# Shorter tail and retuned schedule in the MoE half of the gated cross-attention block: a two-part read of the last shared chunk, moved transposes and router steps, an early ScalarE Relu

A Trainium2 kernel in raw Bass, reviewed for correctness before it was run.

## The reference

~~~python
import numpy as np
import jax
import jax.numpy as jnp
def _softmax(x, axis=-1):
    return jax.nn.softmax(x, axis=axis)
def _gelu(x):
    return jax.nn.gelu(x, approximate=True)
def _silu(x):
    return jax.nn.silu(x)
def _sigmoid(x):
    return jax.nn.sigmoid(x)
def _layernorm(x, axis=-1, eps=1e-05):
    m = jnp.mean(x, axis=axis, keepdims=True)
    v = jnp.var(x, axis=axis, keepdims=True)
    return (x - m) / jnp.sqrt(v + eps)
def _scatter_add(tgt, idx, src, axis=0):
    return tgt.at[idx].add(src)
def _segment_sum(src, seg, n):
    return jax.ops.segment_sum(src, seg, n)
kernel_name = 'mk_flamingo_gated_d1_seqx_r4_d19e44'
def setup_inputs(seed: int=0):
    np.random.seed(seed)
    _w = jnp.asarray
    def _rec_inputs():
        import jax
        import jax.numpy as jnp
        _rk = jax.random.key(seed)
        x = 7.22e-05 + 1 * jax.random.normal(jax.random.fold_in(_rk, 1), (4, 512, 256), jnp.float32)
        _lenS = 512 - jax.random.randint(jax.random.fold_in(_rk, 7), (4,), 0, max(1, 512 // 4) + 1, jnp.int32)
        _lenS2 = 1024 - jax.random.randint(jax.random.fold_in(_rk, 8), (4,), 0, max(1, 1024 // 4) + 1, jnp.int32)
        _ctx_768P = jax.random.normal(jax.random.fold_in(_rk, 11), (4, 16, 192), jnp.float32)
        _ctx_768c = jax.random.dirichlet(jax.random.fold_in(_rk, 511), 0.3 * jnp.ones((16,), jnp.float32), (4, 1024))
        _ctx_768t = jnp.einsum('bsk,bkd->bsd', _ctx_768c, _ctx_768P)
        _ctx_768t = _ctx_768t * jax.lax.rsqrt(jnp.mean(jnp.square(_ctx_768t)) + 1e-12) * 0.953939
        ctx_768 = -0.000191848 + 0.999787 * (_ctx_768t + 0.3 * jax.random.normal(jax.random.fold_in(_rk, 611), (4, 1024, 192), jnp.float32))
        _g = jax.random.normal(jax.random.fold_in(_rk, 9001), (2, 1), jnp.float32)
        _g = jnp.sign(_g) * jnp.maximum(jnp.abs(_g), 1.0) + (_g == 0) * 1.0
        g_xattn = _g[0]
        g_ffn = _g[1]
        return (x, ctx_768, g_xattn, g_ffn)
    x, ctx_768, g_xattn, g_ffn = _rec_inputs()
    def _L0_xattn_setup():
        import jax, jax.numpy as jnp
        import numpy as np
        NUM_HEADS = 16
        CLAMP = 10000.0
        key = jax.random.key(seed)
        ks = jax.random.split(key, 8)
        B, Nq, Nkv, Cq, Ckv = (4, 512, 512, 256, 192)
        s_q = 1.0 / np.sqrt(Cq)
        s_kv = 1.0 / np.sqrt(Ckv)
        return {'query': jax.random.normal(ks[0], (B, Nq, Cq), jnp.float32), 'key_value': jax.random.normal(ks[1], (B, Nkv, Ckv), jnp.float32), 'Wq': jax.random.normal(ks[2], (Cq, Cq), jnp.float32) * s_q, 'bq': jnp.zeros((Cq,), jnp.float32), 'Wk': jax.random.normal(ks[3], (Ckv, Cq), jnp.float32) * s_kv, 'bk': jnp.zeros((Cq,), jnp.float32), 'Wv': jax.random.normal(ks[4], (Ckv, Cq), jnp.float32) * s_kv, 'bv': jnp.zeros((Cq,), jnp.float32), 'Wo': jax.random.normal(ks[5], (Cq, Cq), jnp.float32) * s_q, 'bo': jnp.zeros((Cq,), jnp.float32)}
    _L0_xattn_all = _L0_xattn_setup()
    _L0_xattn_in = {k: v for k, v in _L0_xattn_all.items() if k in ('Wq', 'bq', 'Wk', 'bk', 'Wv', 'bv', 'Wo', 'bo')}
    del _L0_xattn_all
    def _L0_ffn_setup():
        import jax, jax.numpy as jnp
        import numpy as np
        D, H, O, E, TOPK = (256, 1024, 256, 8, 2)
        B, S = (4, 256)
        key = jax.random.key(seed)
        ks = jax.random.split(key, 12)
        std = 0.02
        return {'hidden_states': jax.random.normal(ks[0], (B, S, D), dtype=jnp.float32), 'norm_weight': jnp.ones((D,), dtype=jnp.float32), 'router_w': jax.random.normal(ks[1], (E, D), dtype=jnp.float32) * std, 'sw1': jax.random.normal(ks[2], (D, H), dtype=jnp.float32) * (1.0 / np.sqrt(D)), 'sb1': jnp.zeros((H,), dtype=jnp.float32), 'sw2': jax.random.normal(ks[3], (H, O), dtype=jnp.float32) * (1.0 / np.sqrt(H)), 'sb2': jnp.zeros((O,), dtype=jnp.float32), 'ew1': jax.random.normal(ks[4], (E, D, H), dtype=jnp.float32) * (1.0 / np.sqrt(D)), 'eb1': jnp.zeros((E, H), dtype=jnp.float32), 'ew2': jax.random.normal(ks[5], (E, H, O), dtype=jnp.float32) * (1.0 / np.sqrt(H)), 'eb2': jnp.zeros((E, O), dtype=jnp.float32)}
    _L0_ffn_all = _L0_ffn_setup()
    _L0_ffn_in = {k: v for k, v in _L0_ffn_all.items() if k in ('norm_weight', 'router_w', 'sw1', 'sb1', 'sw2', 'sb2', 'ew1', 'eb1', 'ew2', 'eb2')}
    del _L0_ffn_all
    return {'x': x, 'ctx_768': ctx_768, 'g_xattn': g_xattn, 'g_ffn': g_ffn, 'L0_xattn_Wq': _L0_xattn_in['Wq'], 'L0_xattn_bq': _L0_xattn_in['bq'], 'L0_xattn_Wk': _L0_xattn_in['Wk'], 'L0_xattn_bk': _L0_xattn_in['bk'], 'L0_xattn_Wv': _L0_xattn_in['Wv'], 'L0_xattn_bv': _L0_xattn_in['bv'], 'L0_xattn_Wo': _L0_xattn_in['Wo'], 'L0_xattn_bo': _L0_xattn_in['bo'], 'L0_ffn_norm_weight': _L0_ffn_in['norm_weight'], 'L0_ffn_router_w': _L0_ffn_in['router_w'], 'L0_ffn_sw1': _L0_ffn_in['sw1'], 'L0_ffn_sb1': _L0_ffn_in['sb1'], 'L0_ffn_sw2': _L0_ffn_in['sw2'], 'L0_ffn_sb2': _L0_ffn_in['sb2'], 'L0_ffn_ew1': _L0_ffn_in['ew1'], 'L0_ffn_eb1': _L0_ffn_in['eb1'], 'L0_ffn_ew2': _L0_ffn_in['ew2'], 'L0_ffn_eb2': _L0_ffn_in['eb2']}
def reference(x, ctx_768, g_xattn, g_ffn, L0_xattn_Wq, L0_xattn_bq, L0_xattn_Wk, L0_xattn_bk, L0_xattn_Wv, L0_xattn_bv, L0_xattn_Wo, L0_xattn_bo, L0_ffn_norm_weight, L0_ffn_router_w, L0_ffn_sw1, L0_ffn_sb1, L0_ffn_sw2, L0_ffn_sb2, L0_ffn_ew1, L0_ffn_eb1, L0_ffn_ew2, L0_ffn_eb2):
    import jax
    import jax.numpy as jnp
    def _L0_xattn_ref(query, key_value, Wq, bq, Wk, bk, Wv, bv, Wo, bo):
        import jax, jax.numpy as jnp
        import numpy as np
        NUM_HEADS = 16
        CLAMP = 10000.0
        B, Nq, Cq = query.shape
        Nkv = key_value.shape[1]
        H = NUM_HEADS
        D = Cq // H
        scale = D ** (-0.5)
        q = (query @ Wq + bq).reshape(B, Nq, H, D).transpose(0, 2, 1, 3)
        k = (key_value @ Wk + bk).reshape(B, Nkv, H, D).transpose(0, 2, 1, 3)
        v = (key_value @ Wv + bv).reshape(B, Nkv, H, D).transpose(0, 2, 1, 3)
        attn = jnp.einsum('bhqd,bhkd->bhqk', q, k) * scale
        attn = jnp.clip(attn, -CLAMP, CLAMP)
        attn = jax.nn.softmax(attn, axis=-1)
        attn = jnp.where(jnp.any(jnp.isnan(attn)), jnp.asarray(1.0 / Nkv, attn.dtype), attn)
        x = jnp.einsum('bhqk,bhkd->bqhd', attn, v).reshape(B, Nq, Cq)
        return x @ Wo + bo
    def _L0_ffn_ref(hidden_states, norm_weight, router_w, sw1, sb1, sw2, sb2, ew1, eb1, ew2, eb2):
        import jax, jax.numpy as jnp
        import numpy as np
        D, H, O, E, TOPK = (256, 1024, 256, 8, 2)
        B, S = (4, 256)
        b, s, d = hidden_states.shape
        var = jnp.mean(jnp.square(hidden_states), axis=-1, keepdims=True)
        normed = hidden_states * jax.lax.rsqrt(var + 1e-08) * norm_weight
        shared = jnp.maximum(normed @ sw1 + sb1, 0.0) @ sw2 + sb2
        flat = normed.reshape(-1, d)
        T = flat.shape[0]
        probs = jax.nn.sigmoid(flat @ router_w.T)
        scores, idx = jax.lax.top_k(probs, TOPK)
        w = scores / (jnp.sum(scores, axis=-1, keepdims=True) + 1e-06)
        comb = jnp.zeros((T, E), dtype=flat.dtype)
        comb = comb.at[jnp.arange(T)[:, None], idx].add(w)
        h = jnp.maximum(jnp.einsum('td,edh->teh', flat, ew1) + eb1[None, :, :], 0.0)
        eo = jnp.einsum('teh,eho->teo', h, ew2) + eb2[None, :, :]
        routed = jnp.einsum('teo,te->to', eo, comb)
        return shared + routed.reshape(b, s, -1)
    x = x + jnp.tanh(g_xattn[0]) * _L0_xattn_ref(_layernorm(x, axis=-1), ctx_768, L0_xattn_Wq, L0_xattn_bq, L0_xattn_Wk, L0_xattn_bk, L0_xattn_Wv, L0_xattn_bv, L0_xattn_Wo, L0_xattn_bo)
    x = x + jnp.tanh(g_ffn[0]) * _L0_ffn_ref(_layernorm(x, axis=-1), L0_ffn_norm_weight, L0_ffn_router_w, L0_ffn_sw1, L0_ffn_sb1, L0_ffn_sw2, L0_ffn_sb2, L0_ffn_ew1, L0_ffn_eb1, L0_ffn_ew2, L0_ffn_eb2)
    return x
_drawn_inputs = setup_inputs
def setup_inputs(seed=0):
    import zlib
    import numpy as np
    out = dict(_drawn_inputs(seed))
    spreads = {'L0_xattn_bq': (0.0, 0.1),
     'L0_xattn_bk': (0.0, 0.1),
     'L0_xattn_bv': (0.0, 0.1),
     'L0_xattn_bo': (0.0, 0.1),
     'L0_ffn_norm_weight': (1.0, 0.2),
     'L0_ffn_sb1': (0.0, 0.1),
     'L0_ffn_sb2': (0.0, 0.1),
     'L0_ffn_eb1': (0.0, 0.1),
     'L0_ffn_eb2': (0.0, 0.1)}
    factors = {}
    for name, (base, spread) in spreads.items():
        noise = np.random.default_rng([zlib.crc32(name.encode()), seed]).standard_normal(out[name].shape)
        drawn = base * np.exp(spread * noise) if base else spread * noise
        out[name] = jnp.asarray(drawn.astype(out[name].dtype))
    for name, factor in factors.items():
        out[name] = (out[name] * factor).astype(out[name].dtype)
    return out
~~~

## The kernel before

This version passed the check below.

Parts that the change does not touch are left out, as marked.

~~~python
from contextlib import ExitStack
import concourse.bass as bass
from concourse import mybir
ALU = mybir.AluOpType
ACT = mybir.ActivationFunctionType
AX = mybir.AxisListType
F32 = mybir.dt.float32
F32R = mybir.dt.float32r
BF16 = mybir.dt.bfloat16
I32 = mybir.dt.int32
U32 = mybir.dt.uint32
P = 128
LN_EPS, RMS_EPS, TOP_EPS = 1e-5, 1e-8, 1e-6
Z_LOW, Z_HIGH = -88.7, 16.635533
CLAMP = 10000.0
LOGIT_SAFE, SUM_SAFE = 40.0, 1e10
ORDER = "FFHFFFHFFHFFFHFFHFFHF"
COMBINE_E = [14,15,16,17,18,19,20,21]
AHEAD = 5
def flamingo_block(nc, x, ctx_kv, g_xattn, g_ffn, wq, bq, wk, bk, wv, bv, wo, bo,
                   norm_w, router_w, sw1, sb1, sw2, sb2, ew1, eb1, ew2, eb2, out):
    B, NQ, D = x.shape
    _, NK, CK = ctx_kv.shape
    E, _, H = ew1.shape
    HEADS, DH, BLK = 16, 16, 32
    PH = P // DH
    SCALE = float(DH) ** -0.5
    QT = NQ // P
    T = B * QT
    KT = NK // P
    KD = D // P
    CH = CK // 2
    HM = H // P
    GROUPS = HEADS // 4
    CHUNK = 2 * P
    SHARED = B * NQ // CHUNK
    FULL, HALF, MAIN = ORDER.count("F"), ORDER.count("H"), len(ORDER)
    SLOTS = ((2 * B * NQ - E) // P + E) // 2
    LISTED = HALF + SLOTS
    CAP = B * NQ + CHUNK
    S, F, HF = "shared", "routed, two tiles of tokens", "routed, one tile of tokens"
    ROUTED = [(F if kind == "F" else HF, ORDER[:r].count(kind)) for r, kind in enumerate(ORDER)]
    CHUNKS = [(S, c) for c in range(AHEAD)] + ROUTED + [(S, c) for c in range(AHEAD, SHARED)]
    LATE = SLOTS - FULL
    SETS = MAIN + 2
    def set_of(i):
        kind, c = CHUNKS[i]
        return (0 if c < AHEAD else SETS - 1) if kind == S else i - AHEAD + 1
    def one_tile(i):
        return CHUNKS[i][0] == HF
    def tiles_of(i):
        return 1 if one_tile(i) else 2
    def listed(s):
        kind, j = ROUTED[s - 1]
        return j if kind == HF else HALF + j
    def relus(f):
        return sum(not one_tile(k // 4) or k % 4 >= 2 for k in range(f + 1))
    def last_of(s):
        return max(i for i in range(len(CHUNKS)) if set_of(i) == s)
    PASSES = ((0, 0), (0, 1), (1, 0))
    ROWS = len(PASSES) * DH
    DEEP = 5
    W_K, W_V, W_Q, W_O = range(4)
# ... lines 64 to 66 left out
    k_rows = nc.dram_tensor("k_rows", (B, 2, D, NK), F32).ap()
    q_rows = nc.dram_tensor("q_rows", (B, 2, D, NQ), F32).ap()
    slot_x = nc.dram_tensor("slot_x", (E * CAP, D + 1), F32).ap()
    y_tok = nc.dram_tensor("y_tok", (2 * B * NQ + CHUNK, D), F32).ap()
    y_late = nc.dram_tensor("y_late", (2 * B * NQ + CHUNK, D), F32).ap()
    maxima = nc.dram_tensor("maxima", (B, HEADS // 2, P, 2 * NQ), F32).ap()
    b1_cols = nc.dram_tensor("b1_cols", (E + 1, P, HM), F32).ap()
    with ExitStack() as top:
        def sem(name):
            return top.enter_context(nc.semaphore(name))
        def sb(name, shape, dt=F32, scope=top):
            return scope.enter_context(nc.sbuf_tensor(name, shape, dt))
        x_sb = sb("x_sb", [P, T, D])
        normed = sb("normed", [P, T, D + 1])
        wo_p = [sb(f"wo_p{i}", [P, KD, D], F32R) for i in range(2)]
        ident = sb("ident", [P, P])
        before = sb("before", [P, P])
        ones = sb("ones", [P, P])
        bo_bc = sb("bo_bc", [P, D])
        tanh_g = sb("tanh_g", [P, 2])
        g_bc = sb("g_bc", [P, 2])
        rw_t = sb("rw_t", [P, KD, E])
        iota_e = sb("iota_e", [P, E])
        iota_s = sb("iota_s", [P, LISTED])
        stat6 = sb("stat6", [P, QT, 6])
        mv = sb("mv", [P, 2, QT, 2])
        rs = sb("rs", [P, 2, QT])
        ra = sb("ra", [P, QT])
        rt = sb("rt", [P, QT])
        ms = sb("ms", [P, QT])
        half_neg = sb("half_neg", [P, QT])
        z_all = sb("z_all", [P, T, 2])
        e_all = sb("e_all", [P, 2, T])
        r_all = sb("r_all", [P, 2, T])
        dest = sb("dest", [P, 2, T], U32)
        flag = sb("flag", [1, 1], I32)
        one = ExitStack()
        k_stack = sb("k_stack", [P, HEADS // 2, NK], F32R, one)
        q_stack = sb("q_stack", [P, HEADS // 2, NQ], F32R, one)
        zero_t = sb("zero_t", [P, 4 * D], F32, one)
        v_sb = [sb(f"v{n}", [P, KT, HEADS, DH + 1], F32, one) for n in range(B)]
        qkv = ExitStack()
        ctx_raw = [sb(f"ctx_raw{i}", [P, KT, CK], F32, qkv) for i in range(2)]
        ctx_p = [sb(f"ctx_p{i}", [CH, 2, NK], F32R, qkv) for i in range(2)]
        rows = ExitStack()
        bias_rows = sb("bias_rows", [P, P], F32, rows)
        b1_all = sb("b1_all", [P, E + 1, HM], F32, rows)
# ... lines 114 to 222 left out
        sc = [top.enter_context(nc.psum_tensor(f"sc{i}", [P, 2, 512], F32)) for i in range(3)]
        pv = top.enter_context(nc.psum_tensor("pv", [P, 512], F32))
        mb = top.enter_context(nc.psum_tensor("mb", [P, 512], F32))
# ... lines 226 to 282 left out
        raw2_in = [sem(f"raw2_in{i}") for i in range(2)]
        biases_in = [sem(f"biases_in{i}") for i in range(3)]
        w1_hi = sem("w1_hi")
        w1_lo = sem("w1_lo")
# ... lines 287 to 291 left out
        h_split = sem("h_split")
        y_done = sem("y_done")
        y_read = sem("y_read")
        y_out = [sem(f"y_out{i}") for i in range(2)]
        gathered = [sem(f"gathered{i}") for i in range(4)]
        combined = sem("combined")
        zeros_out = sem("zeros_out")
        late_zero = sem("late_zero")
        late_in = sem("late_in")
        late_hi = sem("late_hi")
        late_w1 = sem("late_w1")
        late_w2 = sem("late_w2")
        late_turned = sem("late_turned")
        late_x = sem("late_x")
        late_h = sem("late_h")
        late_relu = sem("late_relu")
        late_split = sem("late_split")
        late_y = sem("late_y")
        late_result = sem("late_result")
        late_out = sem("late_out")
        late_back = sem("late_back")
        late_combined = sem("late_combined")
        stored = sem("stored")
        TX, TC, Q, K, V, N = range(6)
        PREP = []
        for n in range(B):
            PREP += [(n, TC, i) for i in range(4)]
            if n:
                PREP += [(n - 1, Q, m) for m in range(KD)]
            PREP += [(n, K, i) for i in range(KD)]
            if n:
                PREP += [(n - 1, N, 2)]
            if n < B - 1:
                PREP += [(n, K, 2), (n, K, 3), (n, N, 0), (n, V, 0), (n, V, 1), (n, N, 1),
                         (n, TX, 0), (n, V, 2), (n, TX, 1), (n, V, 3)]
            else:
                PREP += [(n, K, 2), (n, K, 3), (n, N, 0), (n, TX, 0), (n, TX, 1), (n, N, 1),
                         (n, V, 0), (n, Q, 0), (n, Q, 1), (n, V, 1), (n, N, 2), (n, V, 2), (n, V, 3)]
        FILLS = len(PREP)
        LN_AT, STATS_AT = (K, 2), (V, 3)
        STAGED = [(n, kind, j) for n, kind, j in PREP if kind in (Q, K)]
        STAGES = len(STAGED)
        BY_ACT = (TX, TC, Q, K)
# ... lines 335 to 341 left out
        def stores(i, before_chunk):
            return sum(tiles_of(k) for k, (kind, _) in enumerate(CHUNKS) if kind != S and k % 2 == i and k < before_chunk)
        def prep_bank(f):
            f %= 8
            return sc[f // 2][:, f % 2, :] if f < 6 else pv[:, :] if f == 6 else mb[:, :]
        def last_in(u):
            return max(f for f in range(FILLS) if f % 8 // 2 == u)
        def norm_staged(n, which):
            return [STAGED.index((n, Q, m) if which == 2 else (n, K, 2 * which + m)) for m in range(KD)]
        def norm_of(s):
            n, kind, j = STAGED[s]
            return at(n, N, 2 if kind == Q else j // 2)
        WO, TN, LOGITS, PLACES = range(4)
        POST = ((WO, 0), (WO, 1), (TN, 0), (TN, 1), (LOGITS, 0), (PLACES, 0))
        NORM_BEFORE = POST.index((TN, 0))
        WS = GROUPS * KT
        POST_AT = [2, 9, 17, 20, 24, 28]
        NORM_AT = 13
        X, EIGHTHS = "x", 8
        LAST_AT = [3, 4, 16, 16, 17, 19]
        ZEROS_AT, LAST_NORM, SLOTS_AT = 10, 12, (20, 22)
        COMBINE_AT = [EIGHTHS * (AHEAD + MAIN) + k for k in COMBINE_E]
        def turn_at(i):
            return 5 if i == AHEAD - 1 else 4 if one_tile(i) else 3
        MB = [(X, 0)]
        for at_e in range(len(CHUNKS) * EIGHTHS):
            MB += [(B - 1, i) for i, when in enumerate(LAST_AT) if when == at_e]
            if at_e % EIGHTHS == turn_at(at_e // EIGHTHS) and at_e // EIGHTHS + 1 < len(CHUNKS):
                MB += [(X, at_e // EIGHTHS + 1)]
        SPLIT_W1, SPLIT_W2 = (B * WS - 12, B * WS - 11), (B * WS - 7, B * WS - 6)
        FIRST_X = (B - 1) * len(POST) + 1
        def mb_bank(k):
            return mb[:, :] if k <= FIRST_X or (k - FIRST_X) % 2 == 0 else sc[2][:, 1, :]
        def result_bank(i):
            return pv[:, :] if i % 2 == 0 else sc[2][:, 0, :]
        def mb_count(what):
            return (B - 1) * len(POST) + MB.index(what) + 1
        STACK = 4 * len(PASSES) * 16
        def post_slot(b, s):
            return POST_AT.index(s) if b > 0 and s in POST_AT else None
        def after(n, kind, t):
            i = POST.index((kind, t))
            return n * len(POST) + i + 1 if n < B - 1 else mb_count((n, i))
        CHECKS = HEADS * B + P * (B + 2)
        STEPS = ("h0 h1 h2 h3 r0 r1 r2 r3".split(), "h0 h1 r0 h2 r1 h3 r2 r3".split())
        def first_at(i):
            return 4 if CHUNKS[i][0] == S else 0
        def hbank(f):
            return sc[f % 4 // 2][:, f % 2, :]
# ... lines 391 to 398 left out
        def _(sp):
# ... lines 400 to 403 left out
            load(w_raw[0:CH, W_V, :].rearrange("p (k n) -> p k n", k=2), wv.rearrange("(k p) n -> p k n", p=CH), loaded_w)
            load(x_sb[:, 0:QT, :], x_t[0], loaded_x[0])
            load(w_raw[:, W_Q, :].rearrange("p (k n) -> p k n", k=KD), wq.rearrange("(k p) n -> p k n", p=P), loaded_w)
            load(ctx_raw[1][:, :, :], ctx_t[1], loaded_ctx[1])
            for n in range(1, B):
                load(x_sb[:, n * QT:(n + 1) * QT, :], x_t[n], loaded_x[n])
            wo_rows = wo.rearrange("(k g j d) n -> g j d k n", k=KD, g=2, j=4)
            for j in range(4):
# ... lines 412 to 500 left out
            def load_biases(s):
# ... lines 502 to 506 left out
                if s >= 3:
                    sp.wait_ge(relu_done, relus(HM // 2 * last_of(s - 3) + HM // 2 - 1))
                    sp.wait_ge(y_read, last_of(s - 3) + 1)
                sp.dma_start(b1_sb[s % 3][:, :], c1).then_inc(biases_in[s % 3], 16)
                sp.dma_start(b2_sb[s % 3][:, :], c2.to_broadcast([P, D])).then_inc(biases_in[s % 3], 16)
            def load_slot(j):
                at, tiles = listed(j + 1), tiles_of(AHEAD + j)
                row = sp.value_load(slot_row[0:1, at:at + 1], min_val=0, max_val=E * CAP - CHUNK)
                if j >= 2:
                    sp.wait_ge(post_read, mb_count((X, AHEAD + j - 2)))
                sp.dma_start(x_in[j % 2][:, 0:tiles, :],
                             slot_x[bass.ds(row, P * tiles), :].rearrange("(t p) d -> p t d", p=P)
# ... lines 519 to 546 left out
            for i in range(2):
                sp.wait_ge(y_out[i], 16 * stores(i, len(CHUNKS)))
            for k in range(4):
                for c in range(2):
# ... lines 551 to 554 left out
            with sp.If(used > FULL):
                sp.wait_ge(y_read, len(CHUNKS))
                for k in range(LATE):
                    j = HALF + FULL + k
# ... lines 559 to 562 left out
                    load(w1_raw[0], ew1[bass.ds(e, 1)].rearrange("e d h -> (e d) h").rearrange("(k p) h -> p k h", p=P), late_in)
                    load(w2_raw[0], ew2[bass.ds(e, 1)].rearrange("e h d -> (e h) d").rearrange("(k p) d -> p k d", p=P), late_in)
                    load(b1_sb[0][:, :], b1_cols[1:E + 1][bass.ds(e, 1)].rearrange("e p m -> (e p) m"), late_in)
                    load(b2_sb[0][:, :], eb2[bass.ds(e, 1), :].to_broadcast([P, D]), late_in)
                    load(x_in[0][:, :, :], slot_x[bass.ds(row, CHUNK), :].rearrange("(t p) d -> p t d", p=P), late_in)
                sp.wait_ge(late_out, 32 * LATE)
                sp.wait_ge(combined, T)
                for c in range(2):
                    load(y_all[c][:, :, :], y_late[c * B * NQ:(c + 1) * B * NQ].rearrange("(t p) d -> p t d", p=P), late_back)
                for t in range(T):
                    sp.wait_ge(late_combined, t + 1)
                    load(out_t[t // QT, t % QT], x_sb[:, t, :], stored)
            with sp.Else():
                for t in range(T):
                    sp.wait_ge(combined, t + 1)
                    if t >= 2 * AHEAD:
                        sp.wait_ge(y_read, AHEAD + MAIN + (t // 2 - AHEAD) + 1)
                    sp.dma_start(out_t[t // QT, t % QT], x_sb[:, t, :]).then_inc(stored, 16)
            sp.wait_ge(stored, 16 * T)
        @block.gpsimd
        def _(pool):
            count = [0]
            def step(ins):
                count[0] += 1
                ins.then_inc(pool_step, 1)
                pool.wait_ge(pool_step, count[0])
            def rsqrt(which, src, eps):
                step(nc.gpsimd.tensor_scalar(ra[:, :], src, eps, None, ALU.add))
                step(nc.gpsimd.tensor_tensor(rs[:, which, :], ra[:, :], half_neg[:, :], ALU.pow))
                step(nc.gpsimd.tensor_tensor(rt[:, :], rs[:, which, :], rs[:, which, :], ALU.mult))
                step(nc.gpsimd.tensor_tensor(rt[:, :], rt[:, :], ra[:, :], ALU.mult))
# ... lines 594 to 611 left out
            nc.gpsimd.affine_select(out=ident[:, :], in_=ident[:, :], compare_op=ALU.not_equal,
                                    fill=1.0, base=0, pattern=[[-1, P]], channel_multiplier=1).then_inc(ident_set, 1)
            step(nc.gpsimd.memset(half_neg[:, :], -0.5))
            step(nc.gpsimd.memset(head_f[:, :], 1.0))
            step(nc.gpsimd.affine_select(out=head_f[:, :], in_=head_f[:, :], compare_op=ALU.is_ge,
# ... lines 617 to 660 left out
            def scatter_y(i):
                pool.wait_ge(y_read, i + 1)
                if i == AHEAD:
                    pool.wait_ge(zeros_out, 16 * (2 * B * NQ // 512))
# ... lines 665 to 680 left out
            with pool.If(used > FULL):
                zeros = h_p[1][0][:, :, :].bitcast(F32)
                pool.wait_ge(y_read, len(CHUNKS))
                step(nc.gpsimd.memset(zeros, 0.0))
                for k in range(2 * B * NQ // 1024):
# ... lines 686 to 702 left out
        def _(act):
# ... lines 704 to 717 left out
            for f, (n, kind, j) in enumerate(PREP):
# ... lines 719 to 759 left out
                if (n, kind, j) == (0, TX, 1):
# ... lines 761 to 763 left out
                    squares += 1
            nc.scalar.activation(tanh_g[:, :], g_bc[:, :], ACT.Tanh).then_inc(tanh_done, 1)
            def w1_high(s):
                act.wait_ge(raw1_in[s % 3], 16 * (s // 3 + 1))
# ... lines 768 to 770 left out
            def w2_high(s):
                act.wait_ge(raw2_in[s % 2], 16 * (s // 2 + 1))
                if s >= 2:
                    act.wait_ge(y_done, last_of(s - 2) + 1)
                nc.scalar.activation(w2_p[s % 2][0][:, :, :], w2_raw[s % 2], ACT.Copy).then_inc(w2_hi, 1)
            def exponentials(ready):
                for u in range(2 * B * WS):
                    w = u // 2
                    act.wait_ge(ready, u + 1)
                    if ready is scores_done:
                        if w >= 3:
                            act.wait_ge(pv_done, w - 2)
                        nc.scalar.activation(prob_3[w % 3][u % 2][:, :, :], sc[u % 3][:, :, :], ACT.Exp,
                                             scale=SCALE).then_inc(exp_done, 1)
                    else:
                        if w >= 2:
                            act.wait_ge(pv_done, w - 1)
                        nc.scalar.activation(prob[w % 2][u % 2][:, :, :], clip[u % 2][:, :, :],
                                             ACT.Exp).then_inc(exp_done, 1)
            act.wait_ge(flag_done, 1)
            held = act.value_load(flag[0:1, 0:1], min_val=0, max_val=CHECKS)
            with act.If(held < CHECKS):
                exponentials(slow_logits)
            with act.Else():
                exponentials(scores_done)
            for i, (chunk, c) in enumerate(CHUNKS):
                s = set_of(i)
                act.wait_ge(biases_in[s % 3], 32 * (s // 3 + 1))
                for q in range(HM // 2):
                    f = i * (HM // 2) + q
                    if q == first_at(i) and i == last_of(s) and s + 1 < SETS:
                        w1_high(s + 1)
                    if one_tile(i) and q < 2:
                        continue
                    act.wait_ge(h_done, f + 1)
                    if f >= 2:
                        act.wait_ge(h_split, f - 1)
                    if one_tile(i):
                        ms, src, copy = range(4 * (q - 2), 4 * (q - 2) + 4), quarters(f), turned(f)
                        high = h_p[i % 2][0][:, :, 0:P]
                    else:
                        ms, src, copy = range(2 * q, 2 * q + 2), hps(f), h_f[f % 2]
                        high = h_p[i % 2][0]
                    for m in ms:
                        last = nc.scalar.activation(copy[:, m % len(ms), :], src[:, m % len(ms), :], ACT.Relu,
                                                    bias=b1_sb[s % 3][:, m:m + 1])
                    for m in ms:
                        last = nc.scalar.activation(high[:, m, :], src[:, m % len(ms), :], ACT.Relu,
                                                    bias=b1_sb[s % 3][:, m:m + 1])
                    last.then_inc(relu_done, 1)
                    if q == 3 and first_at(i) > 3 and i == last_of(s) and s + 1 < SETS:
                        w1_high(s + 1)
                    if q == 3 and s > 0 and set_of(i - 1) != s:
                        w2_high(s)
                    if q == 3 and i == AHEAD:
                        act.wait_ge(dest_done, B)
                        nc.scalar.activation(s_top[:, :, :], z_all[:, :, :], ACT.Exp, scale=-1.0).then_inc(exp_z, 1)
            used = act.value_load(n_used[0:1, 0:1], min_val=0, max_val=SLOTS)
            with act.If(used > FULL):
                for k in range(LATE):
# ... lines 831 to 833 left out
                    for q in range(HM // 2):
# ... lines 835 to 837 left out
                        for m in (2 * q, 2 * q + 1):
                            last = nc.scalar.activation(h_f[q % 2][:, m % 2, :], hps(q)[:, m % 2, :], ACT.Relu,
                                                        bias=b1_sb[0][:, m:m + 1])
                        last.then_inc(late_relu, 1)
# ... lines 842 to 844 left out
        def _(dve):
# ... lines 846 to 933 left out
            def post(n, i):
                kind, t = POST[i]
                bank = filled()
                if kind == WO:
                    dve.wait_ge(bo_added, n + 1)
                    at_rows = x_sb[:, n * QT + 2 * t:n * QT + 2 * t + 2, :]
                    v.scalar_tensor_tensor(at_rows, bank[:, :].rearrange("p (t n) -> p t n", t=2), tanh_g[:, 0:1],
                                           at_rows, ALU.mult, ALU.add).then_inc(post_read, 1)
                    dve.wait_ge(post_read, fill[0])
                    for u in (2 * t, 2 * t + 1):
# ... lines 944 to 1071 left out
            SPLIT_AT = {(0, TC, 2): ((W_K, wk_p, CH),), (0, K, 1): ((W_V, wv_p, CH),),
# ... lines 1073 to 1166 left out
            def general_attention():
# ... lines 1168 to 1196 left out
                for b in range(B):
# ... lines 1198 to 1223 left out
                    if b < B - 1:
                        for i in range(len(POST)):
                            if i == NORM_BEFORE:
                                norm_mlp(b)
# ... lines 1228 to 1238 left out
            def weights_of_two():
# ... lines 1240 to 1249 left out
                settle()
                step(v.scalar_tensor_tensor(w_top[:, :, :], w_top[:, :, :], tanh_g[:, 1:2],
                                            s_sum[:, :].unsqueeze(2).to_broadcast([P, T, 2]), ALU.mult, ALU.mult))
            def split_h(i, q):
                f = i * (HM // 2) + q
                dve.wait_ge(relu_done, relus(f))
                if one_tile(i):
                    hi, lo = (h_p[i % 2][k][:, 4 * (q - 2):4 * (q - 2) + 4, 0:P] for k in range(2))
                    src = turned(f)
# ... lines 1259 to 1262 left out
            def keep_rows(i, q):
                f = i * (HM // 2) + q
                dve.wait_ge(h_done, f + 1)
                v.tensor_copy(h_f[f % 2][:, :, :].rearrange("p a n -> p (a n)"), hbank(f)).then_inc(h_split, 1)
            def read_y(i):
                dve.wait_ge(y_done, i + 1)
                tiles = tiles_of(i)
                y = result_bank(i).rearrange("p (t n) -> p t n", t=2)[:, 0:tiles, :]
                chunk, c = CHUNKS[i]
                s = set_of(i)
                dve.wait_ge(biases_in[s % 3], 32 * (s // 3 + 1))
                dve.wait_ge(y_out[i % 2], 16 * stores(i % 2, i))
                b2 = b2_sb[s % 3][:, :].unsqueeze(1).to_broadcast([P, tiles, D])
                if chunk != S:
                    settle()
                    v.tensor_tensor(y_sb[i % 2][:, 0:tiles, :], y, b2, ALU.add).then_inc(y_read, 1)
                else:
                    step(v.tensor_tensor(y_sb[i % 2][:, :, :], y, b2, ALU.add))
                    settle()
                    v.scalar_tensor_tensor(x_sb[:, 2 * c:2 * c + 2, :], y_sb[i % 2][:, :, :], tanh_g[:, 1:2],
                                           x_sb[:, 2 * c:2 * c + 2, :], ALU.mult, ALU.add).then_inc(y_read, 1)
                dve.wait_ge(y_read, i + 1)
            def combine(t):
                dve.wait_ge(gathered[t // 4], 32)
                for i in range(2):
                    if i == 1:
                        dve.wait_ge(dve_step, count[0] - 1)
                    for u in (t, t + 1):
                        if (i, u) == (1, t + 1):
                            dve.wait_ge(dve_step, count[0])
                        last = v.scalar_tensor_tensor(x_sb[:, u, :], y_all[i][:, u, :], w_top[:, u, i:i + 1],
                                                      x_sb[:, u, :], ALU.mult, ALU.add)
                        if i == 0:
                            step(last)
                        else:
                            last.then_inc(combined, 1)
            tiles = 0
            for i in range(len(CHUNKS)):
                s = set_of(i)
                for q in range(EIGHTHS):
                    at_e = EIGHTHS * i + q
                    if at_e == ZEROS_AT:
                        step(v.memset(zero_rows[:, :, :], 0.0))
                        settle()
                        for t in range(2):
                            step(v.tensor_scalar(zero_rows[:, t, D:D + 1].bitcast(I32),
                                                 normed[:, t, D:D + 1].bitcast(I32), 2 * B * NQ, None, ALU.add))
                    if at_e == LAST_NORM:
                        norm_mlp(B - 1)
                    for k, when in enumerate(LAST_AT):
                        if when == at_e:
                            post(B - 1, k)
                    if at_e == SLOTS_AT[0]:
                        dve.wait_ge(dest_done, B)
                        slot_counts()
                    if at_e == SLOTS_AT[1]:
                        slots()
                    if q == turn_at(i) and i + 1 < len(CHUNKS):
                        split_x(i + 1)
                    if q == 0 and CHUNKS[i][0] == F:
                        w1_low(s + 1)
                    if one_tile(i):
                        if q < 2:
                            keep_rows(i, q)
                        if q in (5, 6):
                            split_h(i, q - 3)
                    elif q < HM // 2:
                        split_h(i, q)
                    if q == (1 if one_tile(i) else 7) and CHUNKS[i][0] != F and i == last_of(s) and s + 1 < SETS:
                        w1_low(s + 1)
                    if q == 6 and s > 0 and set_of(i - 1) != s:
                        w2_low(s)
                    if i == AHEAD + 1 and q == 4:
                        weights_of_two()
                    for _ in range(COMBINE_AT.count(at_e)):
                        combine(tiles)
                        tiles += 2
                if i >= 1:
                    read_y(i - 1)
            for t in range(tiles, T, 2):
                combine(t)
            dve.wait_ge(combined, T)
            read_y(len(CHUNKS) - 1)
            used = dve.value_load(n_used[0:1, 0:1], min_val=0, max_val=SLOTS)
            with dve.If(used > FULL):
                for k in range(LATE):
                    dve.wait_ge(late_in, 80 * (k + 1))
                    dve.wait_ge(late_hi, 2 * k + 1)
                    v.tensor_tensor(w1_p[0][1][:, :, :], w1_raw[0], w1_p[0][0][:, :, :].bitcast(F32),
                                    ALU.subtract).then_inc(late_w1, 1)
                    step(v.tensor_copy(y_row[0][:, :], x_in[0][:, :, D].bitcast(U32)))
                    dve.wait_ge(late_turned, k + 1)
                    split(xt_p[0][0][:, :, :], xt_p[0][1][:, :, :],
                          mb[:, :].rearrange("p (k n) -> p k n", k=KD)).then_inc(late_x, 1)
                    for q in range(HM // 2):
                        dve.wait_ge(late_relu, 4 * k + q + 1)
                        split(h_p[0][0][:, 2 * q:2 * q + 2, :], h_p[0][1][:, 2 * q:2 * q + 2, :],
                              h_f[q % 2][:, :, :]).then_inc(late_split, 1)
                    dve.wait_ge(late_y, k + 1)
                    v.tensor_tensor(y_sb[0][:, :, :], pv[:, :].rearrange("p (t n) -> p t n", t=2),
                                    b2_sb[0][:, :].unsqueeze(1).to_broadcast([P, 2, D]), ALU.add).then_inc(late_result, 1)
                dve.wait_ge(late_back, 32)
                for t in range(T):
                    step(v.scalar_tensor_tensor(x_sb[:, t, :], y_all[0][:, t, :], w_top[:, t, 0:1],
                                                x_sb[:, t, :], ALU.mult, ALU.add))
                    settle()
                    v.scalar_tensor_tensor(x_sb[:, t, :], y_all[1][:, t, :], w_top[:, t, 1:2],
                                           x_sb[:, t, :], ALU.mult, ALU.add).then_inc(late_combined, 1)
            with dve.Else():
                pass
        @block.tensor
        def _(pe):
            mm = nc.tensor.matmul
            def product(dst, lhs, rhs, parts=KD):
                todo = [(k, a, b) for k in range(parts) for a, b in PASSES]
                for i, (k, a, b) in enumerate(todo):
                    last = mm(dst, lhs(a, k), rhs(b, k), start=(i == 0), stop=(i == len(todo) - 1))
                return last
            fill = [0]
            def bank():
                fill[0] += 1
                last = fill[0] - (1 if fill[0] <= FIRST_X else 2)
                if last > 0 and fill[0] != FIRST_X + 1:
                    pe.wait_ge(post_read, last)
                return mb_bank(fill[0])
            def prep(f):
# ... lines 1389 to 1392 left out
                if kind == TX:
                    pe.wait_ge(xn_done, n + 1)
                    for t in range(QT):
                        last = nc.tensor.transpose(dst[:, t * P:(t + 1) * P],
                                                   normed[:, n * QT + t, j * P:(j + 1) * P], ident[:, :])
                elif kind == TC:
                    k, half = j % 2, j // 2
                    pe.wait_ge(loaded_ctx[n % 2], 16 * (n // 2 + 1))
                    for t in range(4):
                        last = nc.tensor.transpose(dst[0:CH, t * P:(t + 1) * P],
                                                   ctx_raw[n % 2][:, 4 * half + t, k * CH:(k + 1) * CH], ident[:, :])
                elif kind == Q:
                    pe.wait_ge(w_split, 3)
                    pe.wait_ge(dve_read, at(n, TX, KD - 1) + 1)
                    last = product(dst, lambda a, k: wq_p[a][:, k, j * P:(j + 1) * P], lambda a, k: xn_p[a][:, k, :])
                elif kind == K:
                    m, half = j % 2, j // 2
                    pe.wait_ge(w_split, 1)
# ... lines 1411 to 1534 left out
            def general_attention():
                u = 0
                for b in range(B):
                    for g in range(GROUPS):
# ... lines 1539 to 1542 left out
                        for i in range(2):
                            for kt in range(KT):
                                if kt:
                                    pe.wait_ge(slow_step, slow_at(b, g, i, kt))
                                elif i or g or b:
                                    pe.wait_ge(slow_high, (b * GROUPS + g) * 2 + i)
                                for a in range(2):
# ... lines 1550 to 1553 left out
                for b in range(B):
# ... lines 1555 to 1560 left out
                    if b < B - 1:
                        for i in range(len(POST)):
                            post(b, i)
            pe.wait_ge(flag_done, 1)
# ... lines 1565 to 1571 left out
            def hidden(i, q):
                s = set_of(i)
                f = i * (HM // 2) + q
                if q == 0:
                    pe.wait_ge(post_read, mb_count((X, i)))
                    pe.wait_ge(w1_lo, s + 1)
                if f >= 4 and one_tile(i - 1) and q < 2:
                    pe.wait_ge(h_split, f - 3)
                elif f >= 4:
                    pe.wait_ge(relu_done, relus(f - 4))
                if not one_tile(i):
                    for r in range(2):
                        m = 2 * q + r
                        last = product(hps(f)[:, r, :], lambda a, k: w1_p[s % 2][a][:, k, m * P:(m + 1) * P],
                                       lambda a, k: xt_p[i % 2][a][:, k, :])
                elif q < 2:
                    last = product(hbank(f), lambda a, k: xt_p[i % 2][a][:, k, 0:P],
                                   lambda a, k: w1_p[s % 2][a][:, k, q * 512:(q + 1) * 512])
# ... lines 1590 to 1594 left out
            def results(i, e):
                s = set_of(i)
                if e == 0:
                    pe.wait_ge(w2_lo, s + 1)
                    pe.wait_ge(h_split, (i + 1) * HM // 2)
                    if i >= 2:
                        pe.wait_ge(y_read, i - 1)
                if one_tile(i):
                    t, ks = 0, range(2 * e, 2 * e + 2)
                else:
                    t, ks = e // 2, range(e % 2 * HM // 2, (e % 2 + 1) * HM // 2)
                for k in ks:
                    for a, b in PASSES:
                        last = mm(result_bank(i)[:, t * D:(t + 1) * D], h_p[i % 2][a][:, k, t * P:(t + 1) * P],
                                  w2_p[s % 2][b][:, k, :], start=((k, a, b) == (0, 0, 0)),
                                  stop=((k, a, b) == (HM - 1, 1, 0)))
                if e == 3:
                    last.then_inc(y_done, 1)
            pe.wait_ge(pv_read, B * GROUPS)
            for i in range(len(CHUNKS)):
                for q in range(EIGHTHS):
                    for k, when in enumerate(LAST_AT):
                        if when == EIGHTHS * i + q:
                            post(B - 1, k)
                    if q == turn_at(i) and i + 1 < len(CHUNKS):
                        turn_x(i + 1)
                    kind, part = STEPS[one_tile(i)][q]
                    if kind == "h":
                        hidden(i, int(part))
                    elif i >= 1:
                        results(i - 1, int(part))
            for e in range(4):
                results(len(CHUNKS) - 1, e)
            used = pe.value_load(n_used[0:1, 0:1], min_val=0, max_val=SLOTS)
            with pe.If(used > FULL):
# ... lines 1630 to 1651 left out
_INS = ['x', 'ctx_768', 'g_xattn', 'g_ffn', 'L0_xattn_Wq', 'L0_xattn_bq', 'L0_xattn_Wk', 'L0_xattn_bk',
# ... lines 1653 to 1655 left out
def kernel(**inputs):
# ... lines 1657 to 1661 left out
    for name in _INS:
        a = np.ascontiguousarray(inputs[name])
        arrays[f"in_{name}"] = a
        args.append(nc.dram_tensor(f"in_{name}", a.shape, mybir.dt.from_np(a.dtype), kind="ExternalInput").ap())
    out = nc.dram_tensor("out", inputs["x"].shape, F32, kind="ExternalOutput").ap()
# ... lines 1667 to 1670 left out
~~~

## The change

The change shortens the end of the kernel. The bias of the last shared chunk is added to `x_sb` before its matmuls end, and each 128-token tile of the result is then added and stored as soon as that tile is complete, so VectorE and the store of the first tile overlap TensorE's work on the second. It also moves some transposes of the next chunk one step earlier, respaces the last batch's router steps, and issues a small Relu before the chunk loop.

~~~diff
--- before.py
+++ after.py
@@ -94,8 +94,9 @@
         ra = sb("ra", [P, QT])
         rt = sb("rt", [P, QT])
         ms = sb("ms", [P, QT])
         half_neg = sb("half_neg", [P, QT])
+        relu_set = sb("relu_set", [P, QT])
         z_all = sb("z_all", [P, T, 2])
         e_all = sb("e_all", [P, 2, T])
         r_all = sb("r_all", [P, 2, T])
         dest = sb("dest", [P, 2, T], U32)
@@ -310,8 +311,11 @@
         late_result = sem("late_result")
         late_out = sem("late_out")
         late_back = sem("late_back")
         late_combined = sem("late_combined")
+        last_based = sem("last_based")
+        first_tile_done = sem("first_tile_done")
+        first_tile_read = sem("first_tile_read")
         stored = sem("stored")
         TX, TC, Q, K, V, N = range(6)
         PREP = []
         for n in range(B):
@@ -357,13 +361,13 @@
         WS = GROUPS * KT
         POST_AT = [2, 9, 17, 20, 24, 28]
         NORM_AT = 13
         X, EIGHTHS = "x", 8
-        LAST_AT = [3, 4, 16, 16, 17, 19]
-        ZEROS_AT, LAST_NORM, SLOTS_AT = 10, 12, (20, 22)
+        LAST_AT = [3, 4, 16, 16, 18, 20]
+        ZEROS_AT, LAST_NORM, SLOTS_AT = 10, 12, (21, 22)
         COMBINE_AT = [EIGHTHS * (AHEAD + MAIN) + k for k in COMBINE_E]
         def turn_at(i):
-            return 5 if i == AHEAD - 1 else 4 if one_tile(i) else 3
+            return 5 if i == AHEAD - 1 else 4 if one_tile(i) else 2 if i == 0 or one_tile(i - 1) else 3
         MB = [(X, 0)]
         for at_e in range(len(CHUNKS) * EIGHTHS):
             MB += [(B - 1, i) for i, when in enumerate(LAST_AT) if when == at_e]
             if at_e % EIGHTHS == turn_at(at_e // EIGHTHS) and at_e // EIGHTHS + 1 < len(CHUNKS):
@@ -574,9 +578,11 @@
                     load(out_t[t // QT, t % QT], x_sb[:, t, :], stored)
             with sp.Else():
                 for t in range(T):
                     sp.wait_ge(combined, t + 1)
-                    if t >= 2 * AHEAD:
+                    if t == T - 2:
+                        sp.wait_ge(first_tile_read, 1)
+                    elif t >= 2 * AHEAD:
                         sp.wait_ge(y_read, AHEAD + MAIN + (t // 2 - AHEAD) + 1)
                     sp.dma_start(out_t[t // QT, t % QT], x_sb[:, t, :]).then_inc(stored, 16)
             sp.wait_ge(stored, 16 * T)
         @block.gpsimd
@@ -792,8 +798,9 @@
             with act.If(held < CHECKS):
                 exponentials(slow_logits)
             with act.Else():
                 exponentials(scores_done)
+            nc.scalar.activation(relu_set[:, :], half_neg[:, :], ACT.Relu)
             for i, (chunk, c) in enumerate(CHUNKS):
                 s = set_of(i)
                 act.wait_ge(biases_in[s % 3], 32 * (s // 3 + 1))
                 for q in range(HM // 2):
@@ -1281,8 +1288,24 @@
                     settle()
                     v.scalar_tensor_tensor(x_sb[:, 2 * c:2 * c + 2, :], y_sb[i % 2][:, :, :], tanh_g[:, 1:2],
                                            x_sb[:, 2 * c:2 * c + 2, :], ALU.mult, ALU.add).then_inc(y_read, 1)
                 dve.wait_ge(y_read, i + 1)
+            def base_last():
+                i = len(CHUNKS) - 1
+                s, c = set_of(i), CHUNKS[i][1]
+                dve.wait_ge(biases_in[s % 3], 32 * (s // 3 + 1))
+                at_rows = x_sb[:, 2 * c:2 * c + 2, :]
+                v.scalar_tensor_tensor(at_rows, b2_sb[s % 3][:, :].unsqueeze(1).to_broadcast([P, 2, D]), tanh_g[:, 1:2],
+                                       at_rows, ALU.mult, ALU.add).then_inc(last_based, 1)
+            def read_last():
+                i = len(CHUNKS) - 1
+                c = CHUNKS[i][1]
+                y = result_bank(i).rearrange("p (t n) -> p t n", t=2)
+                dve.wait_ge(last_based, 1)
+                for t, ready, count_, read in ((0, first_tile_done, 1, first_tile_read), (1, y_done, i + 1, y_read)):
+                    dve.wait_ge(ready, count_)
+                    v.scalar_tensor_tensor(x_sb[:, 2 * c + t, :], y[:, t, :], tanh_g[:, 1:2], x_sb[:, 2 * c + t, :],
+                                           ALU.mult, ALU.add).then_inc(read, 1)
             def combine(t):
                 dve.wait_ge(gathered[t // 4], 32)
                 for i in range(2):
                     if i == 1:
@@ -1341,9 +1364,10 @@
                     read_y(i - 1)
             for t in range(tiles, T, 2):
                 combine(t)
             dve.wait_ge(combined, T)
-            read_y(len(CHUNKS) - 1)
+            base_last()
+            read_last()
             used = dve.value_load(n_used[0:1, 0:1], min_val=0, max_val=SLOTS)
             with dve.If(used > FULL):
                 for k in range(LATE):
                     dve.wait_ge(late_in, 80 * (k + 1))
@@ -1607,8 +1631,10 @@
                     for a, b in PASSES:
                         last = mm(result_bank(i)[:, t * D:(t + 1) * D], h_p[i % 2][a][:, k, t * P:(t + 1) * P],
                                   w2_p[s % 2][b][:, k, :], start=((k, a, b) == (0, 0, 0)),
                                   stop=((k, a, b) == (HM - 1, 1, 0)))
+                if e == 1 and i == len(CHUNKS) - 1:
+                    last.then_inc(first_tile_done, 1)
                 if e == 3:
                     last.then_inc(y_done, 1)
             pe.wait_ge(pv_read, B * GROUPS)
             for i in range(len(CHUNKS)):
~~~

## The check

The check is the build for the chip, then a run in the instruction-level simulator with its race detector on. The run must end, and the outputs must be finite and agree with the reference within bounds. The ways it can end:

A. it passes
B. a data race: two accesses to the same memory (SBUF, PSUM or DRAM) that nothing orders, a PSUM bank conflict among them
C. a semaphore race: a wait that different increments can meet, or an increment or clear that is not ordered with a wait and can change what the wait sees
D. deadlock or hang: instructions wait on each other for ever, whether the build finds the cycle, the simulator stops, or the run times out
E. NaN or inf turns up in an output or on the way
F. wrong values: finite, but they differ from the reference by more than the check allows
G. a read of memory that was never written or still holds another tile's data, or an access out of bounds
H. the build refuses the kernel: no space, an operand or instruction that the hardware rules do not allow, or a check of the builder such as low-precision accumulation
I. the chip stops the program with an error

## The review, before the run

**Last result bank (least trusted).** There are 29 chunks, so the last is `i = 28`. `result_bank(28)` is `pv[:, :]`, a `[P, 512]` fp32 tensor, which is exactly one 2 KiB bank per partition.
- `results(28, e)` uses `t = e // 2`. Steps `e = 0, 1` fill columns 0..255 and `e = 2, 3` fill columns 256..511 of that same bank.
- The new `if e == 1 and i == len(CHUNKS) - 1: last.then_inc(first_tile_done, 1)` releases VectorE after `e = 1`.
- PE then goes straight into `e = 2`. Nothing in `results` waits on `first_tile_read`; only SP waits on it.
- `read_last` waits for `first_tile_done` and reads `y[:, 0, :]`, on all 128 partitions of `pv`.

No semaphore orders that read against the 24 matmuls of `e = 2, 3`. The columns are disjoint, but the bank and the quadrants are the same. The Trainium skill's PSUM page says that a TensorE write and a VectorE read of one bank and quadrant collide even at different columns, and that the hardware does not arbitrate.

The overlap is real. All eight `combine` pairs are placed by step 5 of chunk 28, and `read_y(27)` and `base_last` follow. VectorE can therefore be waiting when `first_tile_done` arrives. Its read takes about (120 + 256) / 0.96 ≈ 390 ns. The remaining 24 matmuls of 256 columns take at least 24 × 107 ns ≈ 2.6 µs.

Elsewhere the visible code keeps engines apart by whole banks. `hbank` rotates over four banks, `result_bank` alternates, `mb_bank` alternates with a wait two fills back, and the old `read_y(28)` waited for `y_done` 29.

**Counts at the tail.** `last_based`, `first_tile_done` and `first_tile_read` each get one increment and are waited for at 1. `y_read` still ends at 29, because tile 1 carries it. SP waits for `first_tile_read` at `t = 14`, and at `t = 15` for `y_read` ≥ 26 + 2 + 1 = 29. These balance.

**`x_sb` rows 14 and 15.** `dve.wait_ge(combined, T)` precedes `base_last`, and `dve.wait_ge(last_based, 1)` precedes the tile reads. Tile 14 is stored only after `first_tile_read`. The bias load is covered by `biases_in[1]` ≥ 256, the same expression as in `read_y`. Safe.

**Numerics.** `x + g*b2 + g*y` replaces `x + g*(y + b2)`, a rounding difference only. The start flag of `e = 2` clears written bits but not tile 0's data, as it did before.

**Fill order.** `MB`, PE and VectorE all derive from the same `LAST_AT` and `turn_at`, with posts before turns. The new order is X0=19, X1=20, WO0=21, WO1=22, X2=23, TN0=24, TN1=25, LOGITS=26, X3=27, PLACES=28, X4=29. Fill 20 skips the `post_read` wait and uses `sc[2][:, 1, :]`; `pe.wait_ge(pv_read, B * GROUPS)` before the loop covers the earlier exponentials. Later fills wait two back. `i == 0` guards `one_tile(-1)`.

**Deadlock.** A turn at step 2 makes hidden step 2 wait behind the transpose. Its bank wait is two fills old, and its slot load waits only for X(i−1). The new schedule adds no visible cycle. `slot_counts` still follows PLACES (20, then 21) and still waits for `dest_done`.

**`relu_set`.** ScalarE reads `half_neg`, which Pool sets early. The Pool normalisation that uses `half_neg` should precede `flag_done`, though that chain is partly out of view. Nobody reads the output. It costs 16 bytes per partition and the change adds three semaphores. SBUF looks well filled, so a small space risk remains.

Chances: A 16%, B 74%, C 2%, D 2%, E 0.5%, F 1%, G 1%, H 3%, I 0.5%.

Forecast: B

## The result

The version failed with a data race.

~~~text
PsumBankConflict: PSUM bank conflict (core 0): DVE READ(pv) and the earlier PE WRITE(pv) both use PSUM bank 6, partitions 0-31, and nothing orders them: the earlier instruction is PE instruction #4228 and engine DVE is only synchronized with PE instructions through #4204. Two engines may not access one 2048-byte PSUM bank within the same 32-partition quadrant at the same time, reads included and whether or not their bytes overlap (here partitions 0-127 on PE and 0-127 on DVE): the bank is one single-ported RAM per partition and the hardware does not arbitrate. On trn2 the NEFF runs to completion and NRT reports TRAINIUM_NC_ERROR_TYPE_PSUM_COLLISION (NRT_EXEC_COMPLETED_WITH_ERR, code 1004), a colliding read can return corrupted data and a colliding Activation or DVE write is mostly dropped; measured for every pairing of a PE write, an Activation read or write and a DVE read or write in one block, clean across quadrants and across banks. Order the two with a semaphore wait, or put them on different banks. (neuron-cc's scheduler fences such pairs, in a pass concourse does not run; Tile serializes the accesses to each PSUM bank.)
Prior Instruction I-20415 :  PE Matmult out=[dt.float32@pv_set+256:[[512, 128], [1, 256]]] in=[dt.float32r@w2_p00_set+1792:[[2048, 128], [1, 256]], dt.float32r@h_p01_set+1920:[[2048, 128], [1, 128]]] start_tensor_calc=False stop_tensor_calc=True tile_size=(128, 128) tile_position=(0, 0)  update:S[y_done]++1
Current Instruction I-12596 : DVE TensorScalarPtr wait:S[first_tile_done]>=1 out=[dt.float32@x_sb_set+3584:[[4096, 128], [1, 256]]] in=[dt.float32@pv_set:[[512, 128], [1, 256]], dt.float32@tanh_g_set+1:[[2, 128], [1, 1]], dt.float32@x_sb_set+3584:[[4096, 128], [1, 256]]] op0=AluOpType.mult reverse0=False op1=AluOpType.add reverse1=False apply_transpose=False is_tensor_scalar_addr=False is_scalar_tensor_tensor=True is_tensor_tensor_scan=False negate_second_output=False  update:S[first_tile_read]++1
~~~

## The repair

A later version passed the same check. Against the failing version:

~~~diff
--- before.py
+++ after.py
@@ -372,18 +372,22 @@
             MB += [(B - 1, i) for i, when in enumerate(LAST_AT) if when == at_e]
             if at_e % EIGHTHS == turn_at(at_e // EIGHTHS) and at_e // EIGHTHS + 1 < len(CHUNKS):
                 MB += [(X, at_e // EIGHTHS + 1)]
         SPLIT_W1, SPLIT_W2 = (B * WS - 12, B * WS - 11), (B * WS - 7, B * WS - 6)
         FIRST_X = (B - 1) * len(POST) + 1
         def mb_bank(k):
             return mb[:, :] if k <= FIRST_X or (k - FIRST_X) % 2 == 0 else sc[2][:, 1, :]
         def result_bank(i):
             return pv[:, :] if i % 2 == 0 else sc[2][:, 0, :]
+        def result_of(i, t):
+            if i == len(CHUNKS) - 1 and t == 1:
+                return hbank(HM // 2 * i)[:, 0:D]
+            return result_bank(i)[:, t * D:(t + 1) * D]
         def mb_count(what):
             return (B - 1) * len(POST) + MB.index(what) + 1
         STACK = 4 * len(PASSES) * 16
         def post_slot(b, s):
             return POST_AT.index(s) if b > 0 and s in POST_AT else None
         def after(n, kind, t):
             i = POST.index((kind, t))
             return n * len(POST) + i + 1 if n < B - 1 else mb_count((n, i))
         CHECKS = HEADS * B + P * (B + 2)
@@ -1293,23 +1297,22 @@
                 i = len(CHUNKS) - 1
                 s, c = set_of(i), CHUNKS[i][1]
                 dve.wait_ge(biases_in[s % 3], 32 * (s // 3 + 1))
                 at_rows = x_sb[:, 2 * c:2 * c + 2, :]
                 v.scalar_tensor_tensor(at_rows, b2_sb[s % 3][:, :].unsqueeze(1).to_broadcast([P, 2, D]), tanh_g[:, 1:2],
                                        at_rows, ALU.mult, ALU.add).then_inc(last_based, 1)
             def read_last():
                 i = len(CHUNKS) - 1
                 c = CHUNKS[i][1]
-                y = result_bank(i).rearrange("p (t n) -> p t n", t=2)
                 dve.wait_ge(last_based, 1)
                 for t, ready, count_, read in ((0, first_tile_done, 1, first_tile_read), (1, y_done, i + 1, y_read)):
                     dve.wait_ge(ready, count_)
-                    v.scalar_tensor_tensor(x_sb[:, 2 * c + t, :], y[:, t, :], tanh_g[:, 1:2], x_sb[:, 2 * c + t, :],
+                    v.scalar_tensor_tensor(x_sb[:, 2 * c + t, :], result_of(i, t), tanh_g[:, 1:2], x_sb[:, 2 * c + t, :],
                                            ALU.mult, ALU.add).then_inc(read, 1)
             def combine(t):
                 dve.wait_ge(gathered[t // 4], 32)
                 for i in range(2):
                     if i == 1:
                         dve.wait_ge(dve_step, count[0] - 1)
                     for u in (t, t + 1):
                         if (i, u) == (1, t + 1):
                             dve.wait_ge(dve_step, count[0])
@@ -1623,19 +1626,19 @@
                     pe.wait_ge(h_split, (i + 1) * HM // 2)
                     if i >= 2:
                         pe.wait_ge(y_read, i - 1)
                 if one_tile(i):
                     t, ks = 0, range(2 * e, 2 * e + 2)
                 else:
                     t, ks = e // 2, range(e % 2 * HM // 2, (e % 2 + 1) * HM // 2)
                 for k in ks:
                     for a, b in PASSES:
-                        last = mm(result_bank(i)[:, t * D:(t + 1) * D], h_p[i % 2][a][:, k, t * P:(t + 1) * P],
+                        last = mm(result_of(i, t), h_p[i % 2][a][:, k, t * P:(t + 1) * P],
                                   w2_p[s % 2][b][:, k, :], start=((k, a, b) == (0, 0, 0)),
                                   stop=((k, a, b) == (HM - 1, 1, 0)))
                 if e == 1 and i == len(CHUNKS) - 1:
                     last.then_inc(first_tile_done, 1)
                 if e == 3:
                     last.then_inc(y_done, 1)
             pe.wait_ge(pv_read, B * GROUPS)
             for i in range(len(CHUNKS)):
                 for q in range(EIGHTHS):
~~~

## Which parts matter

Each of these was run through the same check:

- only the part of the repair at lines 381 to 381 (from `def mb_count(what):`) of the failing version: failed with a data race, as before
- the repair without its part at lines 1302 to 1302 (from `y = result_bank(i).rearrange("p (t n) -> p t n", t=2)`) of the failing version: passed the check
- the repair without its part at lines 1632 to 1632 (from `last = mm(result_bank(i)[:, t * D:(t + 1) * D], h_p[i % 2][a][:, k, t `) of the failing version: failed with a data race, as before

## Why

There are 29 chunks, so the last is `i = 28`, and `result_bank(28)` is `pv[:, :]`: `[P, 512]` fp32, one full 2 KiB bank. In `results`, `t, ks = e // 2, ...` puts tile 0 in columns 0..255 (steps `e = 0, 1`) and tile 1 in columns 256..511 of that same bank (steps `e = 2, 3`).

The old `read_y(28)` waited for `y_done` 29, which comes after every write. The change adds an increment halfway:

- PE: `if e == 1 and i == len(CHUNKS) - 1: last.then_inc(first_tile_done, 1)`, then straight on to `e = 2`.
- VectorE: `read_last` waits for `first_tile_done` and reads `y[:, 0, :]` on all 128 partitions.

PE never waits on `first_tile_read`; only SP does. So the read of tile 0 is ordered after tile 0's matmuls but not against those of tile 1. Different columns do not help, because the rule goes by bank and quadrant.

The numbers in the message fit. Each step issues 4 values of `k` times 3 passes, 12 matmuls, so `e = 2, 3` issue 24. VectorE is synchronized through #4204, and the write named is #4228, 24 later. That write has output `pv_set+256`, weights at `w2_p00_set+1792` (7 × 256), moves `y_done` and has the stop flag: it is `(k, a, b) = (7, 1, 0)` of tile 1. The VectorE instruction waits on `first_tile_done` and writes `x_sb_set+3584`, which is row 14 (14 × 256), tile 0 of the last chunk.

The repair's `result_of` moves tile 1 of chunk 28 to `hbank(HM // 2 * i)[:, 0:D]`. That is `hbank(112)`, or `sc[0][:, 0, :]`, a bank other than `pv`. PE then writes there while VectorE reads `pv`, and VectorE reads tile 1 only after `y_done`. The borrowed bank last held hidden fill 112. At `e == 0` PE waits for `h_split` 116, which VectorE reaches only after waiting on ScalarE's Relus, so the earlier readers are done. The repair is a cure: the two accesses no longer share a bank.

The runs separate the parts.

- The definition of `result_of` alone failed as before, since nothing uses it.
- Leaving out the matmul line (1632) failed as before, since PE still writes tile 1 into `pv`. By the code, that line, with the definition, is what takes tile 1 out of `pv`; the two alone were not run.
- Deleting the old `y = ...` line has nothing to do with it: the repair without that deletion passed.
- The VectorE operand `result_of(i, t)` must follow tile 1 to its new bank, or it would read columns of `pv` that chunk 28 no longer writes there. This was not run.

The repair leaves `relu_set`, `LAST_AT`, `SLOTS_AT`, `turn_at` and `base_last` as they were and passes, so none of them caused the failure.

The evidence does not settle how far the two accesses overlap in time. The message calls the PE write the earlier one and objects to the missing order, not to a measured overlap.

## On a chip

Yes, whenever the read overlaps tile 1's matmuls. The Trainium skill's PSUM page reports, measured on trn2, that a TensorE write and a VectorE read of one bank and quadrant raise `PSUM_COLLISION` (status 1004) even at disjoint columns, and that the read mostly returns wrong data; here that would reach row 14 of `x_sb` and the output. Whether a given chip run overlaps depends on timing that nothing here measures.

## The review in hindsight

The review named the fault and its letter. The deciding step was to work out `result_bank(28)` as a single bank, place `e = 2, 3` in columns 256..511 of it, and then look for a wait on PE: "Nothing in `results` waits on `first_tile_read`; only SP waits on it." Its count of 24 unordered matmuls is the distance from #4204 to #4228 in the message. Treating disjoint columns as no protection closed the argument.

One statement is stronger than its support: "The overlap is real." It rests on a latency estimate and on where the `combine` calls stand, and the message lists the PE write as the earlier access. The conclusion did not need it, because a missing order is enough for the checker.

The other suspicions (the retuned fill order, the early Relu, SBUF space) were rated low, and the repaired version, which keeps all three, passed.

## What to carry to other kernels

When a change lets a reader start on half of a PSUM result, check whether the writer's remaining matmuls go to the same 2 KiB bank. A completion increment orders the read after the first half only, and disjoint columns do not separate two engines. Give the second half another bank and move both the write and the read there, after checking that the borrowed bank's last readers are covered by a wait the writer already makes, and that whatever writes that bank next waits for the new read.
